# A change to a kernel

A Trainium2 kernel in raw Bass. Each change is traced through the code before it is run; then its result is given, and at the end why.

## The inputs

From the reference program:

~~~python
kernel_name = 'mk_gnn_resnorm_d4_gnn_r16_6c43f1'
~~~

The reference program's inputs, by name, type and shape:

~~~text
x: float32 [6250, 64]
src: int32 [200000]
dst: int32 [200000]
edge_attr_16: float32 [200000, 16]
edge_attr_8: float32 [200000, 8]
edge_weight: float32 [200000]
edge_weight1: float32 [200000, 1]
L0_gnn_w1: float32 [2, 64, 64]
L0_gnn_root1: float32 [64, 64]
L0_gnn_b1: float32 [64]
L0_gnn_w2: float32 [2, 64, 64]
L0_gnn_root2: float32 [64, 64]
L0_gnn_b2: float32 [64]
L1_gnn_weight: float32 [256, 64]
L1_gnn_bias: float32 [64]
L1_gnn_trans_weight: float32 [8, 64]
L1_gnn_attention_weight: float32 [64, 1]
L1_gnn_edge_attention_weight: float32 [64, 1]
L1_gnn_agg_weights: float32 [3]
L2_gnn_w1: float32 [64, 16]
L2_gnn_b1: float32 [16]
L2_gnn_w2: float32 [16, 32]
L2_gnn_b2: float32 [32]
L2_gnn_w3: float32 [32, 64]
L2_gnn_b3: float32 [64]
L2_gnn_lw: float32 [128, 64]
L2_gnn_lb: float32 [64]
L3_gnn_Wn: float32 [64, 64]
L3_gnn_We: float32 [16, 64]
L3_gnn_att_src: float32 [64]
L3_gnn_att_dst: float32 [64]
L3_gnn_att_edge: float32 [64]
~~~

## The kernel

This version passes the check below. Parts that the changes do not touch are left out, as marked.

~~~python
from contextlib import ExitStack
import numpy as np
import concourse.bass as bass
from concourse import mybir
from concourse.alu_op_type import AluOpType as ALU
F32 = mybir.dt.float32
BF16 = mybir.dt.bfloat16
F16 = mybir.dt.float16
F32R = mybir.dt.float32r
I32 = mybir.dt.int32
ACT = mybir.ActivationFunctionType
AX = mybir.AxisListType
P = 128
N = 6250
C = 64
# ... lines 16 to 18 left out
B = 16
T = -(-E // (P * 2 * B)) * 2 * B
EP = P * T
IT = T // (2 * B)
# ... lines 23 to 25 left out
LABELS, EDIM = 8, 16
# ... lines 27 to 31 left out
RANKED = B // 2
SENT = 1 + C + LABELS
RUN = C + LABELS + 2 * C
GROUP_SLOTS = 7
ON_CHIP = {16: (10, 9), 32: (7, 7)}
FIRST_GROUP = {16: 4, 32: 3}
CLASSES = 4
LIT = 2
CLASS = -(-J // CLASSES)
KEY_BLOCKS = -(-T // P)
WIDE_CLASSES = 7
WIDE_CLASS = J // WIDE_CLASSES
WIDE_COLUMNS = (C + 1) * WIDE_CLASS + 1
class Chain:
    def __init__(self, eng, sem, base=0):
        self.eng, self.sem, self.n = eng, sem, base
# ... lines 48 to 53 left out
        self.sem, self.base = sem, 0
# ... lines 55 to 58 left out
def dense(nc, sig, xs, weights, out, width, store=None, bias=None, block=None, scope=None, prepare=None, ready=0, pack=None):
    G = GROUP_SLOTS
    GROUPS = J // G
    with ExitStack() as ctx:
        ctx = scope or ctx
        uid = nc.next_id()
        K = len(xs)
# ... lines 66 to 68 left out
        def sb(name, shape):
            return [ctx.enter_context(nc.sbuf_tensor(f"{name}{uid}_{b}", shape, F32)) for b in range(2)]
# ... lines 71 to 74 left out
        ACCS = 2 if 2 * K + slot // 32 <= 8 and block is None else 1
        acc = [ctx.enter_context(nc.psum_tensor(f"acc{uid}_{b}", [P, 8, slot], F32)) for b in range(ACCS)]
# ... lines 77 to 86 left out
        def _(dve):
# ... lines 88 to 93 left out
            def add_bias(i, b):
# ... lines 95 to 98 left out
                nc.vector.tensor_tensor(out[:, bass.ds(i * G, G), 0:width], acc[b % ACCS][:, 0:G, 0:width], rows, ALU.add).then_inc(saved.sem, 1)
# ... lines 100 to 121 left out
        def _(act):
# ... lines 123 to 131 left out
            def save(i, b):
# ... lines 133 to 135 left out
                nc.scalar.activation(out[:, bass.ds(i * G, G), 0:width], acc[b % ACCS][:, 0:G, 0:width], ACT.Copy).then_inc(saved.sem, 1)
# ... lines 137 to 155 left out
        def _(pe):
# ... lines 157 to 164 left out
            def multiply(i, b):
                pe.wait_ge(turned_sb.sem, turned_sb.base + i + 1)
                pe.wait_ge(saved.sem, saved.base + i + 1 - ACCS)
                to = acc[b % ACCS]
                if K == 2 and pack[1] == G:
                    nc.tensor.matmul(to[:, 0:G, 0:width], xt[1][b][:, 0, :], weights[1], start=True, stop=False)
                    for g in range(G):
                        ins = nc.tensor.matmul(to[:, g, 0:width], xt[0][b][:, g, :], weights[0], start=False, stop=g + 1 == G)
                else:
                    for m, o in enumerate(starts[0]):
                        for k in range(K):
                            ins = nc.tensor.matmul(to[:, o:o + pack[k], 0:width], xt[k][b][:, m, :], weights[k], start=(k == 0), stop=(k == K - 1))
                ins.then_inc(product.sem, 1)
# ... lines 178 to 183 left out
        if store is not None:
            @block.sync
            def _(sp):
                def send(i, b):
                    sp.wait_ge(saved.sem, saved.base + i + 1)
                    sp.dma_start(store[:, bass.ds(i * G, G), :], out[:, bass.ds(i * G, G), 0:store.shape[2]]).then_inc(moved.sem, 16)
# ... lines 190 to 194 left out
def complete_and_fetch(nc, sig, carries, final, n_sum, width, fix_at, running, ends, agg, beside=None, groups=()):
# ... lines 196 to 253 left out
def carry_masks(nc, sig, first, last, link, step_pen, use_pen, block=None, scope=None, ready=None):
    with ExitStack() as ctx:
        uid = nc.next_id()
        ctx = scope or ctx
# ... lines 258 to 263 left out
        def _(pe):
            pe.wait_ge(dve_s.sem, dve_s.base + 1)
            nc.tensor.matmul(ps[:, 0:P], sig["ones"][:], diag[:], start=True, stop=True).then_inc(pe_s.sem, 1)
            pe.wait_ge(dve_s.sem, dve_s.base + 4)
            nc.tensor.matmul(ps[:, P:3 * P], sig["ones"][:], near[:], start=True, stop=True).then_inc(pe_s.sem, 1)
# ... lines 269 to 283 left out
def node_ranges(nc, sig, cnt, begin, end_row, begin_row, block=None, scope=None):
    with ExitStack() as ctx:
        uid = nc.next_id()
        ctx = scope or ctx
        upto = ctx.enter_context(nc.sbuf_tensor(f"upto{uid}", [P, J], F32))
        has = ctx.enter_context(nc.sbuf_tensor(f"has{uid}", [P, J], F32))
        tmp = ctx.enter_context(nc.sbuf_tensor(f"rtmp{uid}", [P, J], F32))
# ... lines 291 to 300 left out
            step(nc.vector.tensor_tensor_scan(upto[:], sig["ones"][:, 0:J], cnt[:], 0.0, ALU.mult, ALU.add))
# ... lines 302 to 311 left out
def layer_norm(nc, sig, y, out, block=None, scope=None, prepare=None):
    with ExitStack() as ctx:
        uid = nc.next_id()
        ctx = scope or ctx
# ... lines 316 to 345 left out
def spline_pass(nc, sig, table, width, edge, parts, scratch, running, final, zeros, cleared=()):
    count, ranked, extra = "count" in edge, edge["ranked"], "extra" in edge
    third = not count
    K = 2 + third
    GATHERED = B - K
    PICKED, FOUND = 1, 1 + WIDE_CLASSES
# ... lines 352 to 355 left out
    per = CHAINED + 2 * count + 4
    with ExitStack() as ctx:
        uid = nc.next_id()
        def sb(name, shape, dt=F32):
            return ctx.enter_context(nc.sbuf_tensor(f"{name}{uid}", shape, dt))
# ... lines 361 to 370 left out
        keys = [zeros[:, B * C + h * (K * P // 2):B * C + (h + 1) * (K * P // 2)].bitcast(F16) for h in range(2)]
        key_lo, key_hi = pair("key_lo", [P, WIDE_CLASSES, K * P], F32R), pair("key_hi", [P, K, WIDE_CLASS])
        if scratch is None:
            scratch = sb("scratch", [P, 2 * C * WIDE_CLASS + RANKED * J])
# ... lines 375 to 378 left out
        one_lo, one_hi = pair("one_lo", [P, RANKED, P], BF16), pair("one_hi", [P, RANKED, J], BF16)
# ... lines 380 to 382 left out
        picked = scratch[:, 2 * C * WIDE_CLASS:2 * C * WIDE_CLASS + RANKED * J].rearrange("p (k j) -> p k j", j=J)
        p_slots = psum("p_slots", [P, 2, 512])
# ... lines 385 to 390 left out
        gathered, stored, staged, indexed, spread_keys = ([sem(f"{n}{h}_") for h in range(2)] for n in ("gathered", "stored", "staged", "indexed", "spread_keys"))
        stepped, counted, weighed, looked_up = (sem(n) for n in ("stepped", "counted", "weighed", "looked_up"))
        turned, turned_sb, same, same_sb, summed, seen_sb, seen_split, looked = (
            sem(n) for n in ("turned", "turned_sb", "same", "same_sb", "summed", "seen_sb", "seen_split", "looked"))
# ... lines 395 to 401 left out
        INIT = 2 * per
        Q = RANKED // GROUP
        @block.sync
        def _(sp):
            def load_keys(h, n):
                of = edge["keys"][bass.ds(n * B, K), :].rearrange("k e -> (k e)").unsqueeze(0)
                sp.dma_start(keys[h][:], of.broadcast_to([P, K * P])).then_inc(spread_keys[h], 16)
# ... lines 409 to 420 left out
            for h in range(2):
                sp.wait_ge(stored[h], 16 * IT * (1 + len(cleared)) + 16)
                sp.wait_ge(spread_keys[h], 16 * (IT + 1))
# ... lines 424 to 433 left out
        def _(act):
# ... lines 435 to 450 left out
            def rank(n, q):
                turn_out(n + q, q)
                act.wait_ge(same, n + q + 1)
                nc.scalar.activation(flat(earlier[q][:]), flat(p_same[:, 0:PAIRS, :]), ACT.Relu).then_inc(same_sb, 1)
                act.wait_ge(summed, n + q + 1)
                nc.scalar.activation(seen_hi[1 - q][:], p_seen, ACT.Copy).then_inc(seen_sb, 1)
            def weigh(h, columns):
                for k in columns:
                    nc.scalar.activation(msg[h][:, k, C:2 * C], msg[h][:, k, 0:C], ACT.Copy, scale=weight[h][:, k:k + 1]).then_inc(weighed, 1)
# ... lines 460 to 478 left out
        def _(pe):
            def look_up(h, k):
                e, bank = k * P, k if k < 2 else h
# ... lines 482 to 507 left out
            def look(n, h, q):
# ... lines 509 to 514 left out
                ins.then_inc(looked, 1)
# ... lines 516 to 518 left out
            with pe.Fori(0, IT) as i:
                for h in range(2):
# ... lines 521 to 527 left out
                    if third:
                        pe.wait_ge(stepped, INIT + per * n + PICKED)
# ... lines 530 to 547 left out
        def _(dve):
            def key_hots(h, step):
                for q in range(WIDE_CLASSES):
                    step(nc.vector.tensor_scalar(key_lo[h][:, q, :], keys[h][:], sig["lanes"][:, q:q + 1], None, ALU.is_equal))
            def key_slots(h, step):
                step(nc.vector.tensor_tensor(key_hi[h][:], repeat(p_iota[:, 0:WIDE_CLASS], K), spread(slot[h][:], WIDE_CLASS), ALU.is_equal))
            def one_hots(h, step):
                if count:
                    step(nc.vector.tensor_tensor(at_lo[h][:], repeat(p_iota[:, 0:P], B), spread(dst_lo[h][:], P), ALU.is_equal))
                    step(nc.vector.tensor_tensor(at_hi[h][:], repeat(p_iota[:, 0:J], B), spread(dst_hi[h][:], J), ALU.is_equal))
                step(nc.vector.tensor_tensor(one_lo[h][:], repeat(p_iota[:, 0:P], RANKED), spread(lo[h][:], P), ALU.is_equal))
                step(nc.vector.tensor_tensor(one_hi[h][:], repeat(p_iota[:, 0:J], RANKED), spread(hi[h][:], J), ALU.is_equal))
            made = [0]
            def first(ins):
# ... lines 562 to 573 left out
            dve.wait_ge(spread_keys[0], 16)
            for q in range(WIDE_CLASSES - 1):
                first(nc.vector.tensor_scalar(key_lo[0][:, q, :], keys[0][:], sig["lanes"][:, q:q + 1], None, ALU.is_equal))
            nc.vector.tensor_scalar(key_lo[0][:, WIDE_CLASSES - 1, :], keys[0][:], sig["lanes"][:, WIDE_CLASSES - 1:WIDE_CLASSES], None, ALU.is_equal).then_inc(stepped, INIT - made[0])
            with dve.Fori(0, IT) as i:
                for h in range(2):
                    n, done = 2 * i + h, [0]
                    def step(ins):
                        ins.then_inc(stepped, 1)
                        done[0] += 1
                    def after(at=None):
                        dve.wait_ge(stepped, INIT + per * n + (done[0] if at is None else at))
                    def pick(columns, banks):
                        mask = key_hi[h][:, columns, :].unsqueeze(2).broadcast_to([P, columns.stop - columns.start, C, WIDE_CLASS])
                        slots = p_slots[:, banks, 0:C * WIDE_CLASS].rearrange("p k (c s) -> p k c s", s=WIDE_CLASS)
                        step(nc.vector.tensor_tensor(found[:, 0:columns.stop - columns.start, :, :], slots, mask, ALU.mult))
# ... lines 590 to 593 left out
                    dve.wait_ge(spread_keys[1 - h], 16 * (i + 1 + h))
# ... lines 595 to 626 left out
                    dve.wait_ge(looked, Q * (n + 1))
# ... lines 628 to 630 left out
                    assert done[0] == per
            dve.wait_ge(stepped, INIT + per * 2 * IT)
            nc.vector.tensor_copy(final[:, 0:width], run[1][:, B - 1, :]).then_inc(stepped, 1)
def store_and_split(nc, sig, make, rows, width, table, parts):
    FULL = (CLASSES - 1) * CLASS
    with ExitStack() as ctx:
# ... lines 637 to 642 left out
        def body(step):
# ... lines 644 to 646 left out
            for k, part in enumerate(parts):
                for to, of in by_class(part, left):
                    step(nc.vector.tensor_copy(to, of))
                if k + 1 < len(parts):
                    for (half, of), (_, to) in zip(by_class(part, left), by_class(part, rest)):
                        step(nc.vector.tensor_tensor(to, of, half, ALU.subtract))
# ... lines 653 to 655 left out
def split_wide(nc, rows, rest, parts, step):
    left = rows
    for k, part in enumerate(parts):
        of = left.rearrange("p (q s) c -> p q c s", s=WIDE_CLASS)
        if len(part.shape) == 3:
            wide = of.shape[2] * WIDE_CLASS
            step(nc.vector.memset(part[:, :, wide:WIDE_COLUMNS].bitcast(F32), 0.0))
            part = part[:, :, 0:wide].rearrange("p q (c s) -> p q c s", s=WIDE_CLASS)
# ... lines 664 to 666 left out
        if k + 1 < len(parts):
            step(nc.vector.tensor_tensor(rest[:].rearrange("p (q s) c -> p q c s", s=WIDE_CLASS), of, part, ALU.subtract))
            left = rest[:]
def turn_keys(nc, sig, block, scope, key, keys):
    uid = nc.next_id()
    turned = scope.enter_context(nc.sbuf_tensor(f"turned_keys{uid}", [P, KEY_BLOCKS, P], F16))
    ps = scope.enter_context(nc.psum_tensor(f"p_keys{uid}", [P, 8, P], F32))
    pe_s, act_s, dve_s, moved = (sig[n] for n in ("pe_step", "act_step", "dve_step", "moved"))
    rounds = [range(k, min(k + 8, KEY_BLOCKS)) for k in range(0, KEY_BLOCKS, 8)]
    made, keys_v = dve_s.base, keys.rearrange("(b t) p -> t b p", t=P)
# ... lines 677 to 679 left out
    def _(pe):
        pe.wait_ge(dve_s.sem, made)
        for n, blocks in enumerate(rounds):
# ... lines 683 to 687 left out
    def _(act):
        nc.scalar.activation(turned[:, KEY_BLOCKS - 1, :], sig["ident"][:], ACT.Copy, scale=0.0).then_inc(act_s.sem, 1)
        for n, blocks in enumerate(rounds):
# ... lines 691 to 705 left out
def graph_pass(nc, sig, table, width, edge, parts, running, final, zeros):
    KS, FIRST = ON_CHIP[width], FIRST_GROUP[width]
    GATHERED = [B - K for K in KS]
    GROUPS = [[slice(0, FIRST), slice(FIRST, K)] for K in KS]
    MOST = [FIRST, max(KS) - FIRST]
    OWN = CLASSES - LIT
    FIRST_MADE, ONE_HOTS, SECOND_MADE, SCALED, per = 1, 1 + OWN, OWN + 4, OWN + 6, OWN + 8
    INIT = 2 * per
    SLOT = 256 if CLASS * width <= 256 else 512
    with ExitStack() as ctx:
        uid = nc.next_id()
        def sb(name, shape, dt=F32):
            return ctx.enter_context(nc.sbuf_tensor(f"{name}{uid}", shape, dt))
# ... lines 719 to 728 left out
        keys = by_half("keys", lambda h: [P, KS[h] * P], F16)
        one_lo = by_half("one_lo", lambda h: [P, CLASSES, KS[h] * P], F32R)
        one_hi = by_half("one_hi", lambda h: [P, KS[h], CLASS])
        picked = [sb(f"picked{g}_", [P, MOST[g], width, CLASS]) for g in range(2)]
        rows = pair("rows", [P, B, width])
        run = pair("run", [P, width, B])
        run_rows = pair("run_rows", [P, B, width])
        p_slots = [ctx.enter_context(nc.psum_tensor(f"p_slots{uid}_{g}", [P, -(-MOST[g] * SLOT // 512), 512], F32)) for g in range(2)]
        p_msg = ctx.enter_context(nc.psum_tensor(f"p_msg{uid}", [P, 512], F32))
        msg = p_msg[:, 0:width * B].rearrange("p (c b) -> p c b", b=B)
        if width == 16:
            weight = [ctx.enter_context(nc.psum_tensor(f"p_weight{uid}_{h}", [P, 512], F32))[:, 0:B] for h in range(2)]
# ... lines 741 to 743 left out
        stepped, looked, copied = (sem(n) for n in ("stepped", "looked", "copied"))
        squared, lit = sig["squared"], sig["lit"]
# ... lines 746 to 748 left out
        def _(sp):
            def load(h, n):
                sp.dma_start(keys[h][:], edge["keys"][bass.ds(n * B, KS[h]), :].rearrange("k e -> (k e)").unsqueeze(0).broadcast_to([P, KS[h] * P])).then_inc(loaded[h], 16)
            for h in range(2):
                cut = slice(h * width // 2, (h + 1) * width // 2)
# ... lines 754 to 756 left out
            with sp.Fori(0, IT) as i:
                for h in range(2):
                    n = 2 * i + h
                    sp.wait_ge(stepped, INIT + per * (n - 1) + ONE_HOTS)
                    sp.sem_inc(sig["rounds"].sem, 1)
                    sp.wait_ge(lit.sem, lit.base + n + 1)
# ... lines 763 to 779 left out
        def _(act):
# ... lines 781 to 787 left out
            def light(h, n, loads):
                act.wait_ge(loaded[h], 16 * loads)
                for q in range(OWN, CLASSES):
                    ins = nc.scalar.activation(one_lo[h][:, q, :], keys[h][:], ACT.Square, bias=sig["lane_bias"][:, q:q + 1], scale=2.0)
                ins.then_inc(squared.sem, 1)
                act.wait_ge(squared.sem, squared.base + n + 1)
                nc.scalar.activation(one_lo[h][:, OWN:CLASSES, :], one_lo[h][:, OWN:CLASSES, :], ACT.Relu, bias=sig["ones"][:, 0:1], scale=-1.0).then_inc(lit.sem, 1)
# ... lines 795 to 799 left out
            light(0, 0, 1)
            light(1, 1, 1)
            with act.Fori(0, IT) as i:
                for h in range(2):
                    n = 2 * i + h
                    act.wait_ge(looked, 2 * n + 4)
                    light(h, n + 2, i + 2)
# ... lines 807 to 813 left out
        def _(pe):
            def multiply(h, g):
                for k in range(KS[h] - FIRST if g else FIRST):
                    at = k * SLOT
                    to = p_slots[g][:, at // 512, at % 512:at % 512 + width * CLASS]
                    e = (g * FIRST + k) * P
                    for q in range(CLASSES):
                        for part_no, part in enumerate(parts):
                            ins = nc.tensor.matmul(to, one_lo[h][:, q, e:e + P], flat(part[:, q, :, :]),
                                                   start=q == 0 and part_no == 0, stop=q == CLASSES - 1 and part_no == len(parts) - 1)
                ins.then_inc(looked, 1)
            pe.sem_inc(looked, 2)
            with pe.Fori(0, IT) as i:
                for h in range(2):
                    n = 2 * i + h
                    pe.wait_ge(stepped, INIT + per * (n - 1) + ONE_HOTS)
                    pe.wait_ge(lit.sem, lit.base + n + 1)
                    multiply(h, 0)
                    pe.wait_ge(stepped, INIT + per * (n - 1) + SECOND_MADE)
                    multiply(h, 1)
        @block.vector
        def _(dve):
            def one_hots(h, step):
                for q in range(OWN):
                    step(nc.vector.tensor_scalar(one_lo[h][:, q, :], keys[h][:], sig["lanes"][:, q:q + 1], None, ALU.is_equal))
            def one_slots(h, step):
                step(nc.vector.tensor_tensor(one_hi[h][:], repeat(sig["iota"][:, 0:CLASS], KS[h]), spread(slot[h][:], CLASS), ALU.is_equal))
            def slots(g, many):
                return flat(p_slots[g][:]).rearrange("p (k s) -> p k s", s=SLOT)[:, 0:many, 0:width * CLASS].rearrange("p k (c s) -> p k c s", s=CLASS)
            for h in range(2):
                nc.vector.memset(carried[h][:, :, 0:1], 0.0)
            nc.vector.memset(run[1][:], 0.0).then_inc(stepped, per + FIRST_MADE)
            dve.wait_ge(loaded[0], 16)
            one_hots(0, lambda ins: ins.then_inc(stepped, 1))
            dve.wait_ge(staged[0], 1)
            one_slots(0, lambda ins: ins.then_inc(stepped, per - FIRST_MADE - OWN))
            with dve.Fori(0, IT) as i:
                for h in range(2):
                    n, done = 2 * i + h, [0]
                    def step(ins):
                        ins.then_inc(stepped, 1)
                        done[0] += 1
                    def after(at=None):
                        dve.wait_ge(stepped, INIT + per * n + (done[0] if at is None else at))
                    def pick(g):
                        many = KS[h] - FIRST if g else FIRST
                        mask = one_hi[h][:, GROUPS[h][g], :].unsqueeze(2).broadcast_to([P, many, width, CLASS])
                        step(nc.vector.tensor_tensor(picked[g][:, 0:many, :, :], slots(g, many), mask, ALU.mult))
                    def gather(g):
                        step(nc.vector.tensor_reduce(rows[h][:, GROUPS[h][g], :], picked[g][:, 0:KS[h] - FIRST if g else FIRST, :, :], AX.X, ALU.add))
                    dve.wait_ge(looked, 2 * n + 3)
                    after()
                    pick(0)
                    assert done[0] == FIRST_MADE
                    dve.wait_ge(loaded[1 - h], 16 * (i + 1 + h))
                    one_hots(1 - h, step)
                    assert done[0] == ONE_HOTS
                    after(FIRST_MADE)
                    gather(0)
                    dve.wait_ge(staged[1 - h], i + 1 + h)
                    one_slots(1 - h, step)
                    dve.wait_ge(looked, 2 * n + 4)
                    pick(1)
                    assert done[0] == SECOND_MADE
                    after()
                    gather(1)
# ... lines 880 to 882 left out
                    assert done[0] == SCALED
# ... lines 884 to 888 left out
                    assert done[0] == per
            dve.wait_ge(stepped, INIT + per * 2 * IT)
            nc.vector.tensor_copy(final[:, 0:width], run[1][:, :, B - 1]).then_inc(stepped, 1)
        squared.base += 2 * IT + 2
        lit.base += 2 * IT + 2
def spread_to_edges(nc, sig, block, node_rows, begin_row, edge_rows, table, first_key, first_rows, saved=0):
# ... lines 895 to 904 left out
            pool.indirect_dma_start(out=first_rows[:], out_offset=None, in_=table, in_offset=offsets(first_key)).then_inc(fetched.sem, 16)
            pool.wait_ge(fetched.sem, fetched.base + 16 * (J + 1))
        fetched.base += 16 * (J + 1)
# ... lines 908 to 920 stand in the diff
        def sb(name, shape, dt=F32):
            return ctx.enter_context(nc.sbuf_tensor(name, shape, dt))
        def pair(name, shape, dt=F32):
            return [sb(f"{name}{h}", shape, dt) for h in range(2)]
        def sem(name):
            return ctx.enter_context(nc.semaphore(name))
        index, place = pair("a_index", [P, GATHERED], I32), pair("a_place", [P, B], I32)
# ... lines 928 to 939 stand in the diff
        label_part = scratch[:, B * C + 2 * PICKED:B * C + 2 * PICKED + B * LABELS].rearrange("p (b l) -> p b l", b=B)
# ... lines 941 to 960 stand in the diff
                sp.dma_start(xdst[h][:], node_rows_v[:, bass.ds(n * B, B), :]).then_inc(loaded[h], 16)
                packed = labels[:, bass.ds(n * (B * P), B * P)].rearrange("l (k p) -> k l p", p=P)
                sp.dma_start(label[h][:], packed).then_inc(loaded[h], 16)
                sp.dma_start(label_row[h][:], label_rows[:, bass.ds(n * B, B), :]).then_inc(loaded[h], 16)
            def load_keys(h, n):
# ... lines 966 to 972 stand in the diff
                load(h, n + 2)
            def store_last(h, i):
                n = 2 * i + h
                sp.wait_ge(stepped, INIT + per * (n + 1))
                sp.dma_start(running_v[:, bass.ds((n - 1) * B, B), :], run[:]).then_inc(stored[1 - h], 16)
            for h in range(2):
                cut = slice(h * RUN // 2, (h + 1) * RUN // 2)
# ... lines 980 to 1000 left out
            for h in range(2):
                sp.wait_ge(stored[h], 16 * (IT + 1))
                sp.wait_ge(spread_keys[h], 16 * (IT + 1))
        @block.gpsimd
        def _(pool):
            def gather(h, i):
                pool.wait_ge(indexed[h], i + 1)
                pool.wait_ge(taken, 2 * i + h + 1)
                pool.sem_inc(sig["rounds"].sem, 1)
                for k in range(GATHERED):
                    pool.indirect_dma_start(out=rows[h][:, K + k, :], out_offset=None, in_=table,
                                            in_offset=offsets(index[h][:, k:k + 1])).then_inc(gathered[h], 16)
# ... lines 1013 to 1019 left out
            gather(0, 0)
            with pool.Fori(0, IT - 1) as i:
                gather(1, i)
                scatter(0, i)
                gather(0, i + 1)
                scatter(1, i)
            gather(1, IT - 1)
# ... lines 1027 to 1031 left out
        def _(act):
# ... lines 1033 to 1037 left out
                nc.scalar.activation(rank[h][:], edge["rank"][:, bass.ds(at, B)], ACT.Copy)
                nc.scalar.activation(key[h][:], edge["src"][:, bass.ds(at, B)], ACT.Copy)
                nc.scalar.activation(held[h][:], edge["keep"][:, bass.ds(at, B)], ACT.Copy).then_inc(staged, 1)
            def weigh(to, of):
# ... lines 1042 to 1053 stand in the diff
                    act.wait_ge(stepped, INIT + per * n)
                    stage_slot(h, (n + 2) * B)
# ... lines 1056 to 1061 stand in the diff
                    act.wait_ge(stepped, INIT + per * n + SCORED)
                    nc.scalar.activation(att[:], score[:], ACT.Sigmoid).then_inc(activated, 1)
                    act.wait_ge(activated, n + 1)
                    weigh(out_rows[h][:, :, 1:LABEL0], xdst[h][:]).then_inc(sent_made, 1)
                    weigh(msg[h][:, :, LABELS:SUMS], rows[h][:, :, 0:C]).then_inc(taken, 1)
                    act.wait_ge(labelled, n + 1)
                    weigh(msg[h][:, :, SUMS:WIDE], p_label[h][:]).then_inc(label_made, 1)
# ... lines 1069 to 1077 stand in the diff
                                                   start=q == 0 and part_no == 0, stop=q == WIDE_CLASSES - 1 and part_no == len(parts) - 1)
                ins.then_inc(looked, 1)
# ... lines 1080 to 1086 stand in the diff
                    pe.wait_ge(label_made, n + 1)
                    for m in range(PRODUCTS):
# ... lines 1089 to 1109 stand in the diff
                    after(1 if k else 0)
                    step(nc.vector.scalar_tensor_tensor(run[:, k, 0:SUMS], before[:, 0:SUMS], keep[b][:, k:k + 1], msg[b][:, k, 0:SUMS], ALU.mult, ALU.add))
                    after(1)
                    step(nc.vector.scalar_tensor_tensor(run[:, k, SUMS:RUN], before[:, SUMS:RUN], pen[b][:, k:k + 1], msg[b][:, k, LABELS:WIDE], ALU.add, ALU.max))
            def both_halves(i, first):
                for h in range(2):
                    n, done = 2 * i + h, [0]
                    def step(ins):
                        ins.then_inc(stepped, 1)
                        done[0] += 1
                    def after(back=0, at=None):
# ... lines 1121 to 1139 stand in the diff
                    dve.wait_ge(loaded[h], 48 * (i + 1))
                    for k in range(B):
                        earlier = first_rows[:, 0:C] if first and h == 0 else xdst[1 - h][:, B - 1, :]
# ... lines 1143 to 1146 left out
                        assert k or done[0] == FIRST_HELD
                    pick(1)
                    assert done[0] == SECOND_MADE
                    step(nc.vector.tensor_tensor(label_part, label_row[h][:], repeat(w_label_att, B), ALU.mult))
                    after(1)
                    gather(1)
                    after(1)
                    step(nc.vector.tensor_reduce(label_score[:], label_part, AX.X, ALU.add))
                    step(nc.vector.tensor_tensor(product[:], xdst[h][:], repeat(w_att, B), ALU.mult))
                    after(1)
                    step(nc.vector.scalar_tensor_tensor(label_score[:], label_score[:], 0.01, label_score[:], ALU.mult, ALU.max))
                    pick(2)
# ... lines 1159 to 1164 stand in the diff
                    after()
                    step(nc.vector.tensor_reduce(score[:], product[:], AX.X, ALU.add))
                    if not first:
# ... lines 1168 to 1174 left out
                    assert done[0] == SCORED
# ... lines 1176 to 1178 left out
                    assert done[0] == PLACED
                    if first and h == 0:
                        nc.vector.memset(label_score[:], 0.0).then_inc(stepped, 2 * B)
                    else:
# ... lines 1183 to 1185 left out
                        assert done[0] == per, (done, per)
# ... lines 1187 to 1193 left out
                ins.then_inc(stepped, 1)
                made[0] += 1
            chains(1, last_step, lambda back: dve.wait_ge(stepped, made[0] - back))
# ... lines 1197 to 1202 stand in the diff
    per = 4 + 2 * B
    KEPT = 4
    def sb(name, shape, dt=F32):
        return ctx.enter_context(nc.sbuf_tensor(name, shape, dt))
# ... lines 1207 to 1210 left out
    rows = pair("s_rows", [P, B, SENT])
# ... lines 1212 to 1216 left out
    p_turn = ctx.enter_context(nc.psum_tensor("s_p_turn", [P, 512], F32))
    p_ef = ctx.enter_context(nc.psum_tensor("s_p_ef", [P, B, C], F32))
    loaded, stored = ([sem(f"s_{n}{h}") for h in range(2)] for n in ("loaded", "stored"))
    stepped, copied, taken, turned, turned_sb, projected, peaked = (
        sem(f"s_{n}") for n in ("stepped", "copied", "taken", "turned", "turned_sb", "projected", "peaked"))
    running_v = running[0:EP, :].rearrange("(p t) c -> p t c", p=P)
    sent_v = sent.rearrange("(p t) c -> p t c", p=P)
    INIT = 2 * per
    @block.sync
    def _(sp):
        for h in range(2):
            cut = slice(h * RUN // 2, (h + 1) * RUN // 2)
# ... lines 1229 to 1236 left out
    def _(act):
        def load(h, n):
            act.dma_start(rows[h][:], sent_v[:, bass.ds(n * B, B), :]).then_inc(loaded[h], 16)
        def messages(h, i):
# ... lines 1241 to 1249 left out
            for m in range(PRODUCTS):
                act.wait_ge(projected, PRODUCTS * n + m + 1)
                cut = slice(m * B // PRODUCTS, (m + 1) * B // PRODUCTS)
# ... lines 1253 to 1265 left out
    def _(pe):
        pe.sem_inc(peaked, PRODUCTS)
        with pe.Fori(0, IT) as i:
            for h in range(2):
# ... lines 1270 to 1275 left out
                for m in range(PRODUCTS):
                    cut = slice(m * B // PRODUCTS, (m + 1) * B // PRODUCTS)
                    nc.tensor.matmul(flat(p_ef[:, cut, :]), label_t[:], flat(w_labels[:, cut, :]), start=True, stop=True).then_inc(projected, 1)
    @block.vector
    def _(dve):
# ... lines 1281 to 1283 left out
        with dve.Fori(0, IT) as i:
            for h in range(2):
                n = [0]
                def step(ins):
                    ins.then_inc(stepped, 1)
                    n[0] += 1
                def after(back=0):
                    dve.wait_ge(stepped, INIT + per * (2 * i + h) + n[0] - back)
                dve.wait_ge(loaded[h], 16 * (i + 1))
                after()
                step(nc.vector.tensor_tensor(keep[h][:, 0:1], rows[h][:, 0, 0:1], last_key[:], ALU.is_equal))
                step(nc.vector.tensor_tensor(keep[h][:, 1:B], rows[h][:, 1:B, 0], rows[h][:, 0:B - 1, 0], ALU.is_equal))
# ... lines 1296 to 1309 left out
                assert n[0] == per, n
        dve.wait_ge(stepped, INIT + per * 2 * IT)
        nc.vector.tensor_copy(final[:, 0:RUN], run[1][:, B - 1, :]).then_inc(stepped, 1)
def softmax_pass(nc, sig, table, edge, attrs, w_row, parts, scratch, running, final, zeros):
    S, W, Z = C + 1 + EDIM, C + 2 + EDIM, C + 1
    KS = (4, 4)
    GATHERED = [B - K for K in KS]
    FIRST = 2
    GROUPS = [[slice(0, FIRST), slice(FIRST, K)] for K in KS]
    MOST = [FIRST, max(KS) - FIRST]
    FIRST_MADE, ONE_HOTS = 1, 1 + WIDE_CLASSES
    SECOND_MADE = ONE_HOTS + 8
    SCORED = SECOND_MADE + 8
    MADE = SCORED + 1
    per = MADE + 4
    with ExitStack() as ctx:
        def sb(name, shape, dt=F32):
            return ctx.enter_context(nc.sbuf_tensor(name, shape, dt))
# ... lines 1328 to 1333 left out
        slot = [sb(f"e_slot{h}", [P, K]) for h, K in enumerate(KS)]
        keys = [sb(f"e_keys{h}", [P, K * P], F16) for h, K in enumerate(KS)]
        one_lo = [sb(f"e_one_lo{h}", [P, WIDE_CLASSES, K * P], F32R) for h, K in enumerate(KS)]
        one_hi = [sb(f"e_one_hi{h}", [P, K, WIDE_CLASS]) for h, K in enumerate(KS)]
        picked = [sb(f"e_picked{g}", [P, MOST[g], Z, WIDE_CLASS]) for g in range(2)]
        rows = pair("e_rows", [P, B, C + 2])
# ... lines 1340 to 1342 left out
        top = pair("e_top", [P, 1 + B])
# ... lines 1344 to 1347 left out
        run_rows = [scratch[:, h * B * W:(h + 1) * B * W].rearrange("p (b c) -> p b c", b=B) for h in range(2)]
        p_slots = [ctx.enter_context(nc.psum_tensor(f"e_p_slots{g}", [P, MOST[g], 512], F32)) for g in range(2)]
        p_attr = ctx.enter_context(nc.psum_tensor("e_p_attr", [P, 2 * B, EDIM], F32))
        p_msg = ctx.enter_context(nc.psum_tensor("e_p_msg", [P, 3 * 512], F32))
        attr = [p_attr[:, h * B:(h + 1) * B, :] for h in range(2)]
        msg, p_factor = p_msg[:, 0:S * B].rearrange("p (c b) -> p c b", b=B), p_msg[:, S * B:(S + 1) * B]
        gathered, stored, staged, indexed, loaded, spread_keys = (
            [sem(f"e_{n}{h}") for h in range(2)] for n in ("gathered", "stored", "staged", "indexed", "loaded", "spread_keys"))
        stepped, turned, activated, looked, copied = (sem(f"e_{n}") for n in ("stepped", "turned", "activated", "looked", "copied"))
        block = ctx.enter_context(nc.Block())
        running_v = running[0:EP, :].rearrange("(p t) c -> p t c", p=P)
        INIT = 2 * per
        PACK = P // EDIM
        @block.sync
        def _(sp):
# ... lines 1363 to 1366 left out
            def load_keys(h, n):
                of = edge["keys"][bass.ds(n * B, KS[h]), :].rearrange("k e -> (k e)").unsqueeze(0)
                sp.dma_start(keys[h][:], of.broadcast_to([P, KS[h] * P])).then_inc(spread_keys[h], 16)
            def store(h, i):
                n = 2 * i + h
                sp.wait_ge(stepped, INIT + per * (n - 1) + ONE_HOTS)
# ... lines 1373 to 1375 left out
            for h in range(2):
                cut = slice(h * W // 2, (h + 1) * W // 2)
# ... lines 1378 to 1387 left out
            for h in range(2):
                sp.wait_ge(stored[h], 16 * (IT + 1))
                sp.wait_ge(spread_keys[h], 16 * (IT + 1))
# ... lines 1391 to 1401 left out
        def _(act):
# ... lines 1403 to 1412 left out
            with act.Fori(0, IT) as i:
                for h in range(2):
# ... lines 1415 to 1417 left out
                    act.wait_ge(stepped, INIT + per * n + SCORED)
# ... lines 1419 to 1428 left out
        def _(pe):
            def multiply(h, g):
                for k in range(KS[h] - FIRST if g else FIRST):
                    e = (g * FIRST + k) * P
                    for q in range(WIDE_CLASSES):
                        for part_no, part in enumerate(parts):
                            ins = nc.tensor.matmul(p_slots[g][:, k, 0:WIDE_COLUMNS], one_lo[h][:, q, e:e + P], part[:, q, :],
                                                   start=q == 0 and part_no == 0, stop=q == WIDE_CLASSES - 1 and part_no == len(parts) - 1)
                ins.then_inc(looked, 1)
            with pe.Fori(0, IT) as i:
                for h in range(2):
                    n = 2 * i + h
                    pe.wait_ge(stepped, INIT + per * (n - 1) + ONE_HOTS)
                    multiply(h, 0)
# ... lines 1443 to 1447 left out
                    multiply(h, 1)
        @block.vector
        def _(dve):
            def one_hots(h, step):
                for q in range(WIDE_CLASSES):
                    step(nc.vector.tensor_scalar(one_lo[h][:, q, :], keys[h][:], sig["lanes"][:, q:q + 1], None, ALU.is_equal))
            def one_slots(h, step):
                step(nc.vector.tensor_tensor(one_hi[h][:], repeat(sig["iota"][:, 0:WIDE_CLASS], KS[h]), spread(slot[h][:], WIDE_CLASS), ALU.is_equal))
            nc.vector.memset(carried[:, :, 0:1], 0.0)
            nc.vector.memset(top[1][:, B:B + 1], -BIG)
            nc.vector.memset(run[1][:], 0.0).then_inc(stepped, per + FIRST_MADE)
            dve.wait_ge(spread_keys[0], 16)
            one_hots(0, lambda ins: ins.then_inc(stepped, 1))
            dve.wait_ge(staged[0], 1)
            one_slots(0, lambda ins: ins.then_inc(stepped, per - ONE_HOTS))
            with dve.Fori(0, IT) as i:
                for h in range(2):
                    n, done = 2 * i + h, [0]
                    def step(ins):
                        ins.then_inc(stepped, 1)
                        done[0] += 1
                    def after(back=0, at=None):
                        dve.wait_ge(stepped, INIT + per * n + (done[0] - back if at is None else at))
                    def pick(g):
                        many = KS[h] - FIRST if g else FIRST
                        slots = p_slots[g][:, 0:many, 0:Z * WIDE_CLASS].rearrange("p k (c s) -> p k c s", s=WIDE_CLASS)
                        mask = one_hi[h][:, GROUPS[h][g], :].unsqueeze(2).broadcast_to([P, many, Z, WIDE_CLASS])
                        step(nc.vector.tensor_tensor(picked[g][:, 0:many, :, :], slots, mask, ALU.mult))
                    def gather(g):
                        step(nc.vector.tensor_reduce(rows[h][:, GROUPS[h][g], 0:Z], picked[g][:, 0:KS[h] - FIRST if g else FIRST, :, :], AX.X, ALU.add))
                    def by_column(t):
                        return t.rearrange("p b c -> p c b")
                    dve.wait_ge(looked, 2 * n + 1)
# ... lines 1481 to 1483 left out
                    dve.wait_ge(spread_keys[1 - h], 16 * (i + 1 + h))
# ... lines 1485 to 1498 left out
                    dve.wait_ge(looked, 2 * n + 2)
# ... lines 1500 to 1533 left out
def complete_softmax(nc, sig, link, final, fix_at, running, ends, agg, groups, beside):
    S, W = C + 1 + EDIM, C + 2 + EDIM
    with ExitStack() as ctx:
        def sb(name, shape):
            return ctx.enter_context(nc.sbuf_tensor(name, shape, F32))
        fixed, diag, tops, weight_t, weight = sb("m_fixed", [P, W]), sb("m_diag", [P, P]), sb("m_tops", [P, P]), sb("m_weight_t", [P, P]), sb("m_weight", [P, P])
        top, neg, scale = sb("m_top", [P, 1]), sb("m_neg", [P, 1]), sb("m_scale", [P, 1])
# ... lines 1541 to 1555 left out
        def _(pe):
            nc.tensor.transpose(pt[:, 0:P], link[:], sig["ident"][:]).then_inc(pe_s.sem, 1)
            pe.wait_ge(dve_s.sem, dve_s.base + 1)
            nc.tensor.matmul(ps[:, 0:P], sig["ones"][:], diag[:], start=True, stop=True).then_inc(pe_s.sem, 1)
# ... lines 1560 to 1564 left out
        def _(act):
            act.wait_ge(dve_s.sem, dve_s.base + 6)
            nc.scalar.activation(weight_t[:], tops[:], ACT.Exp, bias=neg[:]).then_inc(act_s.sem, 1)
            nc.scalar.activation(scale[:], fixed[:, S:W], ACT.Exp, bias=neg[:]).then_inc(act_s.sem, 1)
# ... lines 1569 to 1591 left out
def on_vector(nc, sig, body, block=None):
# ... lines 1593 to 1602 left out
        step = Chain(dve, sig["dve_step"].sem, sig["dve_step"].base)
# ... lines 1604 to 1606 left out
def moves(nc, sig, copies, block=None, after=0):
    with ExitStack() as ctx:
# ... lines 1609 to 1611 left out
        def _(sp):
            if after:
                sp.wait_ge(sig["dve_step"].sem, after)
            for to, of in copies:
                sp.dma_start(to, of).then_inc(moved.sem, 16)
            sp.wait_ge(moved.sem, moved.base + 16 * len(copies))
        moved.base += 16 * len(copies)
def gnn(nc, out, x, src, dst, u, ew, labels, label_rows, attrs, spline1, root1, bias01, spline2, root2, bias02,
# ... lines 1620 to 1622 left out
    with ExitStack() as ctx:
        def dram(name, shape):
            return nc.dram_tensor(name, shape, F32, kind="Internal").ap()
        def sb(name, shape, dt=F32, scope=ctx):
            return scope.enter_context(nc.sbuf_tensor(name, shape, dt))
        sig = {n: Signal(ctx.enter_context(nc.semaphore(n))) for n in
               ("copied", "turned", "turned_sb", "product", "saved", "fetched", "pe_step", "act_step", "dve_step", "pool_step", "moved", "rounds", "squared", "lit")}
# ... lines 1630 to 1652 left out
        sig["lane_bias"] = sb("lane_bias", [P, WIDE_CLASSES])
# ... lines 1654 to 1697 left out
        with ExitStack() as tmp:
# ... lines 1699 to 1701 left out
            many = sb("many", [P, 1], F32, tmp)
            dst_in, src_in, x_in = (tmp.enter_context(nc.semaphore(n)) for n in ("dst_in", "src_in", "x_in"))
            with nc.Block() as block:
# ... lines 1705 to 1707 left out
                def _(sp):
# ... lines 1709 to 1719 left out
                    ):
                        sp.dma_start(to, of).then_inc(moved.sem, 16)
# ... lines 1722 to 1789 left out
        with ExitStack() as tmp:
# ... lines 1791 to 1795 left out
                    step(V.tensor_scalar(sig["lane_bias"][:], sig["lanes"][:], -2.0, None, ALU.mult))
# ... lines 1797 to 1806 left out
            for k in range(2):
                node_rows, to = (xs, h) if k == 0 else (h, y)
# ... lines 1809 to 2071 left out
            def after(block, scope):
                on_vector(nc, sig, lambda step: step(V.tensor_tensor(twice[:], xs[:], xs[:], ALU.add)), block)
                dense(nc, sig, [attr_sum], [wes[:]], y, C, bias=y, block=block, scope=scope, prepare=normalised)
# ... lines 2075 to 2116 left out
~~~

## The check

Each version is built for the chip and then run in the instruction-level simulator with its race detector on. The run must end, and the outputs must be finite and agree with the reference within bounds. A version can fail by a data race, a semaphore race, a deadlock, NaN or inf, wrong values, a read of memory that it has not written, or a refusal by the build. The simulator fills memory that was never written with NaN and refuses most reads of bytes that still belong to an earlier tile.

## Change 1, to the kernel above

~~~diff
--- before.py
+++ after.py
@@ -908,13 +908,15 @@
 def attention_pass(nc, sig, table, edge, labels, label_rows, node_rows, first_rows, w_labels, w_att, w_label_att, parts, scratch, running, final, sent, zeros):
     LABEL0, Z = 1 + C, C + 1
     SUMS, WIDE = LABELS + C, LABELS + 2 * C
-    K, G = 6, 3
+    K, G = 7, 4
+    MOST, EARLY_GROUPS = 2, 2
+    SHARED = EARLY_GROUPS * MOST
     GATHERED = B - K
-    ONE_HOTS = 1 + WIDE_CLASSES
-    FIRST_HELD = ONE_HOTS + 3
-    SECOND_MADE = ONE_HOTS + 2 + B + 1
+    FIRST_MADE, FIRST_HELD = 1, 4
+    SECOND_MADE = FIRST_HELD + B
     THIRD_MADE = SECOND_MADE + 6
-    SCORED = THIRD_MADE + 7
+    FOURTH_MADE = THIRD_MADE + 2
+    SCORED = THIRD_MADE + 9
     PLACED = SCORED + 2
     per = PLACED + 2 * B
     with ExitStack() as ctx:
@@ -928,12 +930,12 @@
         held, keep, pen = pair("a_held", [P, B]), pair("a_keep", [P, B]), pair("a_pen", [P, B])
         rank, key, slot = pair("a_rank", [P, B]), pair("a_key", [P, B]), pair("a_slot", [P, K])
         keys = pair("a_keys", [P, K * P], F16)
-        LATE = (K - K // G) * P
-        one_lo_all = sb("a_one_lo", [P, WIDE_CLASSES, LATE + K // G * P + LATE], F32R)
+        LATE = (K - SHARED) * P
+        one_lo_all = sb("a_one_lo", [P, WIDE_CLASSES, LATE + SHARED * P + LATE], F32R)
         one_lo = [one_lo_all[:, :, 0:K * P], one_lo_all[:, :, LATE:LATE + K * P]]
         one_hi = pair("a_one_hi", [P, K, WIDE_CLASS])
-        PICKED = K // G * Z * WIDE_CLASS
-        picked = [scratch[:, B * C + g * PICKED:B * C + (g + 1) * PICKED].rearrange("p (k c s) -> p k c s", k=K // G, s=WIDE_CLASS) for g in range(2)]
+        PICKED = MOST * Z * WIDE_CLASS
+        picked = [scratch[:, B * C + g * PICKED:B * C + (g + 1) * PICKED].rearrange("p (k c s) -> p k c s", k=MOST, s=WIDE_CLASS) for g in range(2)]
         rows, xdst = pair("a_rows", [P, B, Z]), pair("a_xdst", [P, B, C])
         product = scratch[:, 0:B * C].rearrange("p (b c) -> p b c", b=B)
         label, label_row = pair("a_label", [B * LABELS, P]), pair("a_label_row", [P, B, LABELS])
@@ -941,20 +943,24 @@
         label_score = sb("a_label_score", [P, B])
         score, att = sb("a_score", [P, B]), sb("a_att", [P, B])
         out_rows, msg, run = pair("a_out_rows", [P, B, SENT]), pair("a_msg", [P, B, WIDE]), sb("a_run", [P, B, RUN])
-        p_slots = [ctx.enter_context(nc.psum_tensor(f"a_p_slots{g}", [P, K // G, 512], F32)) for g in range(2)]
+        p_slots = [ctx.enter_context(nc.psum_tensor(f"a_p_slots{g}", [P, MOST, 512], F32)) for g in range(2)]
         p_label = [ctx.enter_context(nc.psum_tensor(f"a_p_label{h}", [P, B, C], F32)) for h in range(2)]
         gathered, indexed, loaded, scattered, spread_keys, stored = (
             [sem(f"a_{n}{h}") for h in range(2)] for n in ("gathered", "indexed", "loaded", "scattered", "spread_keys", "stored"))
         stepped, staged, labelled, activated, looked, sent_made, taken, label_made = (
             sem(f"a_{n}") for n in ("stepped", "staged", "labelled", "activated", "looked", "sent_made", "taken", "label_made"))
+        squared, lit = sig["squared"], sig["lit"]
         block = ctx.enter_context(nc.Block())
         running_v = running[0:EP, :].rearrange("(p t) c -> p t c", p=P)
         node_rows_v = node_rows[0:EP, :].rearrange("(p t) c -> p t c", p=P)
         INIT = 2 * per
         PRODUCTS = B * C // 512
         def columns(h, g):
-            first = g * (K // G) if h else (g - 1) % G * (K // G)
-            return slice(first, first + K // G)
+            early = g < EARLY_GROUPS
+            first = g * MOST if h else K - SHARED + g * MOST if early else (g - EARLY_GROUPS) * MOST
+            return slice(first, min(first + MOST, K if h or early else K - SHARED))
+        def bank(n, g):
+            return p_slots[(G * n + g) % 2]
         @block.sync
         def _(sp):
             def load(h, n):
@@ -966,7 +972,7 @@
                 of = edge["keys"][bass.ds(n * B, K), :].rearrange("k e -> (k e)").unsqueeze(0)
                 sp.dma_start(keys[h][:], of.broadcast_to([P, K * P])).then_inc(spread_keys[h], 16)
             def next_keys(h, i):
-                sp.wait_ge(stepped, INIT + per * (2 * i + h - 1) + ONE_HOTS)
+                sp.wait_ge(lit.sem, lit.base + 2 * i + h + 1)
                 load_keys(h, 2 * i + h + 2)
             def next_loads(h, n):
                 sp.wait_ge(stepped, INIT + per * (n + 1) + PLACED + 1)
@@ -1042,12 +1048,20 @@
                 for k in range(B):
                     ins = nc.scalar.activation(to[:, k, :], of[:, k, :], ACT.Copy, scale=att[:, k:k + 1])
                 return ins
+            def light(h, n, loads):
+                act.wait_ge(spread_keys[h], 16 * loads)
+                for q in range(WIDE_CLASSES):
+                    ins = nc.scalar.activation(one_lo[h][:, q, :], keys[h][:], ACT.Square, bias=sig["lane_bias"][:, q:q + 1], scale=2.0)
+                ins.then_inc(squared.sem, 1)
+                act.wait_ge(squared.sem, squared.base + n + 1)
+                nc.scalar.activation(one_lo[h][:], one_lo[h][:], ACT.Relu, bias=sig["ones"][:, 0:1], scale=-1.0).then_inc(lit.sem, 1)
             act.sem_inc(taken, 2)
             act.sem_inc(label_made, 2)
             for h in range(2):
                 stage_index(h, h * B)
                 stage_slot(h, h * B)
             stage(0, 0)
+            light(0, 0, 1)
             with act.Fori(0, IT) as i:
                 for h in range(2):
                     n = 2 * i + h
@@ -1056,6 +1070,8 @@
                     nc.scalar.activation(keep[h][:], edge["keep"][:, bass.ds(n * B, B)], ACT.Copy)
                     nc.scalar.activation(pen[h][:], edge["keep"][:, bass.ds(n * B, B)], ACT.Copy, bias=-BIG, scale=BIG)
                     stage(1 - h, (n + 1) * B)
+                    act.wait_ge(looked, G * n + EARLY_GROUPS)
+                    light(1 - h, n + 1, i + 1 + h)
                     act.wait_ge(gathered[h], 16 * GATHERED * (i + 1))
                     stage_index(h, (n + 2) * B)
                     act.wait_ge(label_made, n + 2)
@@ -1069,9 +1085,9 @@
         @block.tensor
         def _(pe):
             def multiply(h, g):
-                to = p_slots[(h + g) % 2]
-                for k in range(K // G):
-                    e = (columns(h, g).start + k) * P
+                cut, to = columns(h, g), bank(h, g)
+                for k in range(cut.stop - cut.start):
+                    e = (cut.start + k) * P
                     for q in range(WIDE_CLASSES):
                         for part_no, part in enumerate(parts):
                             ins = nc.tensor.matmul(to[:, k, 0:WIDE_COLUMNS], one_lo[h][:, q, e:e + P], part[:, q, :],
@@ -1080,7 +1096,8 @@
             with pe.Fori(0, IT) as i:
                 for h in range(2):
                     n = 2 * i + h
-                    for g, free in enumerate((SECOND_MADE, THIRD_MADE)):
+                    pe.wait_ge(lit.sem, lit.base + n + 1)
+                    for g, free in enumerate((THIRD_MADE, FOURTH_MADE)):
                         pe.wait_ge(stepped, INIT + per * (n - 1) + free)
                         multiply(h, g)
                     pe.wait_ge(loaded[h], 48 * (i + 1))
@@ -1089,21 +1106,17 @@
                         cut = slice(m * B // PRODUCTS, (m + 1) * B // PRODUCTS)
                         ins = nc.tensor.matmul(flat(p_label[h][:, cut, :]), label[h][:], flat(w_labels[:, cut, :]), start=True, stop=True)
                     ins.then_inc(labelled, 1)
-                    pe.wait_ge(stepped, INIT + per * n + 1)
-                    multiply(h, 2)
+                    for g, free in enumerate((FIRST_MADE, SECOND_MADE)):
+                        pe.wait_ge(stepped, INIT + per * n + free)
+                        multiply(h, 2 + g)
         @block.vector
         def _(dve):
-            def one_hots(h, step):
-                for q in range(WIDE_CLASSES):
-                    step(nc.vector.tensor_scalar(one_lo[h][:, q, :], keys[h][:], sig["lanes"][:, q:q + 1], None, ALU.is_equal))
             def one_slots(h, step):
                 step(nc.vector.tensor_tensor(one_hi[h][:], repeat(sig["iota"][:, 0:WIDE_CLASS], K), spread(slot[h][:], WIDE_CLASS), ALU.is_equal))
             nc.vector.memset(run[:, B - 1, 0:SUMS], 0.0)
             nc.vector.memset(run[:, B - 1, SUMS:RUN], -BIG).then_inc(stepped, per + 1)
-            dve.wait_ge(spread_keys[0], 16)
-            one_hots(0, lambda ins: ins.then_inc(stepped, 1))
             dve.wait_ge(staged, 1)
-            one_slots(0, lambda ins: ins.then_inc(stepped, per - ONE_HOTS))
+            one_slots(0, lambda ins: ins.then_inc(stepped, per - 1))
             def chains(b, step, after):
                 for k in range(B):
                     before = run[:, (k - 1) % B, :]
@@ -1121,19 +1134,18 @@
                         dve.wait_ge(stepped, INIT + per * n + (done[0] - back if at is None else at))
                     def pick(g):
                         cut = columns(h, g)
-                        slots = p_slots[(h + g) % 2][:, :, 0:Z * WIDE_CLASS].rearrange("p k (c s) -> p k c s", s=WIDE_CLASS)
-                        mask = one_hi[h][:, cut, :].unsqueeze(2).broadcast_to([P, K // G, Z, WIDE_CLASS])
+                        many = cut.stop - cut.start
+                        slots = bank(h, g)[:, 0:many, 0:Z * WIDE_CLASS].rearrange("p k (c s) -> p k c s", s=WIDE_CLASS)
+                        mask = one_hi[h][:, cut, :].unsqueeze(2).broadcast_to([P, many, Z, WIDE_CLASS])
                         dve.wait_ge(looked, G * n + g + 1)
-                        step(nc.vector.tensor_tensor(picked[g % 2], slots, mask, ALU.mult))
+                        step(nc.vector.tensor_tensor(picked[g % 2][:, 0:many, :, :], slots, mask, ALU.mult))
                     def gather(g):
-                        step(nc.vector.tensor_reduce(rows[h][:, columns(h, g), :], picked[g % 2], AX.X, ALU.add))
+                        cut = columns(h, g)
+                        step(nc.vector.tensor_reduce(rows[h][:, cut, :], picked[g % 2][:, 0:cut.stop - cut.start, :, :], AX.X, ALU.add))
                     dve.wait_ge(staged, n + 1)
                     dve.wait_ge(taken, n + 1)
                     after()
                     pick(0)
-                    dve.wait_ge(spread_keys[1 - h], 16 * (i + 1 + h))
-                    one_hots(1 - h, step)
-                    assert done[0] == ONE_HOTS
                     one_slots(1 - h, step)
                     after(at=1)
                     gather(0)
@@ -1159,6 +1171,10 @@
                     assert done[0] == THIRD_MADE
                     after()
                     gather(2)
+                    pick(3)
+                    assert done[0] == FOURTH_MADE
+                    after()
+                    gather(3)
                     dve.wait_ge(gathered[h], 16 * GATHERED * (i + 1))
                     after()
                     step(nc.vector.tensor_tensor(product[:], product[:], rows[h][:, :, 0:C], ALU.mult))
@@ -1197,6 +1213,8 @@
             nc.vector.memset(score[:], 0.0).then_inc(stepped, per - 2 * B)
             dve.wait_ge(stepped, INIT + per * (2 * IT + 1))
             nc.vector.tensor_copy(final[:], run[:, B - 1, :]).then_inc(stepped, 1)
+        squared.base += 2 * IT + 1
+        lit.base += 2 * IT + 1
 def source_pass(nc, sig, block, ctx, sent, w_labels, running, final, zeros):
     SUMS = C + LABELS
     PRODUCTS = B * C // 512
~~~

### Trace

1. The hunks in order.
- Constants: K 6→7, G 3→4, MOST=2, EARLY_GROUPS=2, SHARED=4. `ONE_HOTS` is dropped and the step constants are recounted.
- Buffers: `one_lo_all` gets a new cut. `picked` is sized by MOST. `a_keys`, `a_slot` and `a_one_hi` grow with K, and `a_index` shrinks.
- `p_slots` is sized by MOST. `squared` and `lit` come into use, `columns` is rewritten, and `bank` is new.
- SP: `next_keys` waits on `lit`.
- ACT: `light` replaces the DVE one-hots, with one call before the loop and one per half.
- PE: it waits on `lit`, runs four groups and uses new thresholds.
- DVE: one-hots and `spread_keys` waits go. `pick`/`gather` take short groups, and group 3 is added.
- The bases of `squared` and `lit` advance by 2*IT+1.

2. Step counts. `pick(0)` is 1, `one_slots` 2, `gather(0)` 3, first held step 4 = FIRST_HELD. The old constant, ONE_HOTS+3, gives the same composition. The held steps end at 3+B, and `pick(1)` gives 4+B = SECOND_MADE. Then label_part, gather(1), label_score reduction, product, the 0.01 step and pick(2) make +6 = THIRD_MADE. gather(2) and pick(3) add 2 = FOURTH_MADE. Old SCORED was THIRD_MADE+7 with gather(2) inside. Adding pick(3) and gather(3) gives +9. All asserts agree. At the start the memset adds per+1 and `one_slots` adds per-1, giving 2*per = INIT.

3. Columns. For h=0, groups 0 to 3 are 3:5, 5:7, 0:2 and 2:min(4,3)=3. For h=1 they are 0:2, 2:4, 4:6 and 6:7. Each set covers all seven once. `many` is 1 in group 3 of both halves, and `multiply`, `pick` and `gather` all take it from the same slice.

4. The overlap in `one_lo_all`. LATE is 3 blocks of P and the width is 3+4+3=10, as the former 4+2+4. Half 0 owns blocks 0:7, half 1 owns 3:10, so 3:7 is shared. Can `light(1-h, n+1, ...)` overwrite a block that PE still needs? At n=0, groups 0 and 1 read blocks 3:7. Groups 2 and 3 read 0:3, outside half 1. At n=1, early columns 0:4 are blocks 3:7 and late columns 4:7 are blocks 7:10, outside half 0. The overwrite waits for `looked` at `G * n + EARLY_GROUPS`, so 2 at n=0 and 6 at n=1. Those counts are reached only by the last matmul of group 1. The Trainium skill's tensor engine page says MATMULs complete in program order, so the previous half's late groups are finished too. The line that closes it is `act.wait_ge(looked, G * n + EARLY_GROUPS)`.

5. Producer to PE. `light(0,0,1)` raises `lit` to base+1, and PE waits base+n+1 = base+1 at n=0. In trip n ACT lights n+1, and PE in trip n+1 waits base+n+2. The squares increment `squared` once, and ACT waits base+n+1 before the in-place Relu. At the last n=2*IT-1, light number 2*IT runs. The totals are 2*IT+1 on both, matching the base advance.

6. Key loads. At h=0 `light(1, 2i+1, i+1)` needs i+1 loads of keys[1]. At h=1 `light(0, 2i+2, i+2)` needs i+2 loads of keys[0]: for i=IT-1 that is IT+1, the same total SP waits for at the end. `next_keys` reloads keys[h] after `lit` reaches 2i+h+1, which follows every Square that read the buffer. No second load on one semaphore is issued before ACT has waited for the first, so the count of 16 is unambiguous. Rows read now end at T+B+7. The width-16 graph pass prints key counts 10 and 9 per half; its reload lines are left out, so the exact row margin of `keys` cannot be derived there. `turn_keys` also fills a last padded block. No printed line shows an overrun.

7. Values. `lane_bias` is -2*lanes, so Square gives 4*(key-lane)^2: 0 on a match, at least 4 otherwise for integer keys. Relu(1-x) gives 1 or 0. The bias is a [P,1] column of a seven-column tile, q runs to 6, and it is written in an early block before the `for k in range(2)` section. All bytes Relu reads were just written by seven Squares. The instruction covers 7*896=6272 elements per partition, inside the ScalarE limit.

8. PSUM. `bank(h, g)` is (4h+g)%2 = g%2, and bank(n,g) agrees for every n. Group 0 of n follows pick(2) of n-1 through THIRD_MADE. Group 1 follows pick(3) through FOURTH_MADE. Group 2 follows pick(0) through FIRST_MADE, and group 3 follows pick(1) through SECOND_MADE. Each wait names the last reader of that tile. Tiles use 2+2 banks and labels 2+2, eight in all, unchanged.

9. `picked` reuse. PICKED is 2*65*7 = 910 (with J=49), as before. pick(2) writes picked[0] long after gather(0), past several `after(1)`. pick(3) writes picked[1], last read by gather(1). The `after()` before gather(2) waits for everything through pick(2), so for gather(1) too. gather(3) follows another `after()`. The product step has `after()` behind gather(3).

10. one_slots. It reads slot[1-h], staged in ACT trip n-1 before the increment that `staged >= n+1` awaits. It writes one_hi[1-h], last read by pick(3) of n-1, covered by the opening `after()`.

11. Is there a cycle? ACT trip n waits for `looked` 4n+2. PE reaches it with `lit` n+1 from ACT trip n-1 and FOURTH_MADE of n-1. DVE trip n-1 needs groups 2 and 3 of n-1, for which PE waits on labels, `label_made` n and DVE steps. With 2 preset, `label_made` n comes from ACT trip n-3. SP now needs ACT trip n-1, which starts after DVE trip n-2, as the old DVE wait did. At n=0, PE waits per+THIRD_MADE, met by INIT. No printed cycle appears; SP's loop order is left out.

12. Space. one_lo is unchanged. keys add 2*256 bytes, one_hi 56, slot 8, and index loses 8: about 568 bytes per partition. The total cannot be formed. Omitted lines could still name `ONE_HOTS`, but none printed in this pass does.

13. Weighing. The riskiest access is the ACT write over shared blocks 3:7 while PE runs the late groups. It is closed by the `looked` wait of step 4 and disjoint late blocks. Bank reuse and semaphore totals close as well. What remains is the small unseen space margin and omitted lines. The forecast is a pass.

Verdict before the run: it passes the check (chance of passing: 82 in 100).

### Result

The version passed the check. It also gave the right result on a Trainium2 chip.

## Why change 1 passed

A near version was refused by the build:

~~~text
AssertionError: ran out of SBUF while allocating tensor a_run (dt.float32[128, 16, 200]); need 12800B, have 5696B (base=223648, top=229344)
  line 2130, in kernel: gnn(nc, out, **args)
  line 1932, in gnn: attention_pass(nc, sig, att_table, {"src": src_i, "src_slot": wide_slot, "keys": wide_key_rows, "keep": keep, "rank": rank}, labels, label_rows,
  line 944, in attention_pass: out_rows, msg, run = pair("a_out_rows", [P, B, SENT]), pair("a_msg", [P, B, WIDE]), sb("a_run", [P, B, RUN])
  line 923, in sb: return ctx.enter_context(nc.sbuf_tensor(name, shape, dt))
~~~

From that version to this one:

~~~diff
--- before.py
+++ after.py
@@ -910,5 +910,6 @@
     SUMS, WIDE = LABELS + C, LABELS + 2 * C
     K, G = 7, 4
-    MOST = 2
+    MOST, EARLY_GROUPS = 2, 2
+    SHARED = EARLY_GROUPS * MOST
     GATHERED = B - K
     FIRST_MADE, FIRST_HELD = 1, 4
@@ -930,6 +931,6 @@
         rank, key, slot = pair("a_rank", [P, B]), pair("a_key", [P, B]), pair("a_slot", [P, K])
         keys = pair("a_keys", [P, K * P], F16)
-        LATE = (K - MOST) * P
-        one_lo_all = sb("a_one_lo", [P, WIDE_CLASSES, LATE + MOST * P + LATE], F32R)
+        LATE = (K - SHARED) * P
+        one_lo_all = sb("a_one_lo", [P, WIDE_CLASSES, LATE + SHARED * P + LATE], F32R)
         one_lo = [one_lo_all[:, :, 0:K * P], one_lo_all[:, :, LATE:LATE + K * P]]
         one_hi = pair("a_one_hi", [P, K, WIDE_CLASS])
@@ -956,6 +957,7 @@
         PRODUCTS = B * C // 512
         def columns(h, g):
-            first = g * MOST if h else (g - 1) * MOST if g else K - MOST
-            return slice(first, min(first + MOST, K if h or not g else K - MOST))
+            early = g < EARLY_GROUPS
+            first = g * MOST if h else K - SHARED + g * MOST if early else (g - EARLY_GROUPS) * MOST
+            return slice(first, min(first + MOST, K if h or early else K - SHARED))
         def bank(n, g):
             return p_slots[(G * n + g) % 2]
@@ -1069,5 +1071,5 @@
                     nc.scalar.activation(pen[h][:], edge["keep"][:, bass.ds(n * B, B)], ACT.Copy, bias=-BIG, scale=BIG)
                     stage(1 - h, (n + 1) * B)
-                    act.wait_ge(looked, G * n + 1)
+                    act.wait_ge(looked, G * n + EARLY_GROUPS)
                     light(1 - h, n + 1, i + 1 + h)
                     act.wait_ge(gathered[h], 16 * GATHERED * (i + 1))
~~~

The narrowest place is SBUF space. In the near version `LATE = (K - MOST) * P` is 5 blocks of 128 columns, so `one_lo_all` has 5+2+5 = 12 blocks. At 7 classes and 4 bytes a block costs 3584 bytes per partition, 43008 in all. The build stopped at `a_run`: "need 12800B, have 5696B", 7104 bytes short.

Here `SHARED = EARLY_GROUPS * MOST` is 4, so `(K - SHARED) * P` is 3 blocks and the tensor has 3+4+3 = 10 blocks, 35840 bytes. That returns 7168 bytes. `a_run` then has 12864, 64 more than it needs, and it is the last SBUF tensor printed in the pass. The space rule comes from the message, the sizes from the code.

The price is two shared groups instead of one: blocks 3:7 belong to both halves. `columns` sends groups 0 and 1 of either half there and keeps the late groups in private blocks (0:3 or 7:10). `act.wait_ge(looked, G * n + EARLY_GROUPS)` holds the ACT overwrite until both early groups are multiplied. The Trainium skill's tensor engine page says MATMULs complete in program order, so that count also covers the previous half's late groups. The old wait, `G * n + 1`, with this layout would let ACT overwrite group 1's blocks (not run).

The trace in hindsight. The forecast was right. Step 4 decided the ordering: shared blocks 3:7, disjoint late blocks, and the `looked` wait. Steps 3, 8 and 9 closed the group slices, the banks and `picked`. Step 12 counted 568 bytes of growth correctly (512+56+8-8) but left the margin open. It did not see that sharing four blocks instead of two is what makes the version fit. The near message settles that: 5696+7168 = 12864 against 12800. The result also settles the key-row reach of step 6 and the SP loop order left open in step 11, as far as the check and the chip run exercise them. Both rested on left-out lines.

To carry over. When two halves of a double buffer share blocks to save SBUF, recount the allocation in bytes, and check that the overwrite waits for every group reading the shared blocks and that later groups stay in private ones.
